# A change to a kernel

A Trainium2 kernel in raw Bass. Each change is traced through the code before it is run; then its result is given, and at the end why.

## The inputs

From the reference program:

~~~python
kernel_name = 'mk_vit_tower_d1_tok_img768_r4_37714f'
~~~

The reference program's inputs, by name, type and shape:

~~~text
x: float32 [64, 3, 112, 112]
L0_tok_ln1_g: float32 [3840]
L0_tok_ln1_b: float32 [3840]
L0_tok_w1: float32 [3840, 192]
L0_tok_b1: float32 [192]
L0_tok_ln2_g: float32 [960]
L0_tok_ln2_b: float32 [960]
L0_tok_w2: float32 [960, 192]
L0_tok_b2: float32 [192]
L0_attn_ln_g: float32 [192]
L0_attn_ln_b: float32 [192]
L0_attn_qw: float32 [192, 192]
L0_attn_qb: float32 [192]
L0_attn_kw: float32 [192, 192]
L0_attn_kb: float32 [192]
L0_attn_vw: float32 [192, 192]
L0_attn_vb: float32 [192]
L0_attn_inw: float32 [576, 192]
L0_attn_inb: float32 [576]
L0_attn_mow: float32 [192, 192]
L0_attn_mob: float32 [192]
L0_attn_ow: float32 [192, 192]
L0_attn_ob: float32 [192]
L0_ffn_norm1_w: float32 [192]
L0_ffn_norm1_b: float32 [192]
L0_ffn_qkv_w: float32 [576, 192]
L0_ffn_qkv_b: float32 [576]
L0_ffn_proj_w: float32 [192, 192]
L0_ffn_proj_b: float32 [192]
L0_ffn_norm2_w: float32 [192]
L0_ffn_norm2_b: float32 [192]
L0_ffn_w_gate: float32 [192, 8]
L0_ffn_W1: float32 [8, 192, 768]
L0_ffn_b1: float32 [8, 768]
L0_ffn_W2: float32 [8, 768, 192]
L0_ffn_b2: float32 [8, 192]
~~~

## The kernel

This version passes the check below. Parts that the changes do not touch are left out, as marked.

~~~python
from contextlib import ExitStack
import concourse.bass as bass
from concourse import mybir
F32 = mybir.dt.float32
BF16 = mybir.dt.bfloat16
I32 = mybir.dt.int32
U32 = mybir.dt.uint32
ALU = mybir.AluOpType
ACT = mybir.ActivationFunctionType
X = mybir.AxisListType.X
P = 128
B = 64
G = 7
T = G * G
D = 192
H2 = D // 2
# ... lines 17 to 23 left out
NA = 7 * B
NB = 6 * B
# ... lines 26 to 28 left out
ORDER = (0, 1, 2, 3, 4, 8, 9, 10, 5, 6, 7)
GELUS = ((48, 66), (0, 22), (22, 42), (42, 48))
POS = 66
FRONT = 0
STAT = 34
AH = 12
AHD = D // AH
NP = B // 2
E = 8
# ... lines 38 to 50 left out
C_ID = 0
# ... lines 52 to 56 left out
C_EPS = C_NH + 2
C_EI = C_EPS + 2
C_VAL = C_EI + E
# ... lines 60 to 62 left out
C_TRI = C_L8 + E * E
# ... lines 64 to 66 left out
NCONST = C_SC + 2
def run_slots(eng, n, depth, slot, unroll=2, start=0, stop=None):
    def at(t, k, u, full):
        def item(lag):
            if not full and not 0 <= t - lag < n:
                return None
            return (t - lag, (u - lag) % unroll, k + (u - lag) // unroll)
        return item
    first = -(-(depth - 1) // unroll)
    last = n // unroll
# ... lines 77 to 85 left out
class Windows:
    def __init__(self, nc, ctx, sb, sem, A, const, ones, xnT, wqkv, colg, mowT, owT, hall, base_d, pe1, pt1, pp, s):
        self.A = A
        self.mowR = sb("mowR", [P, H2])
        self.nc, self.const, self.ones, self.xnT, self.wqkv, self.colg, self.mowT, self.owT = nc, const, ones, xnT, wqkv, colg, mowT, owT
        self.hall, self.base_d, self.pe1, self.pt1, self.pp, self.s = hall, base_d, pe1, pt1, pp, s
# ... lines 92 to 110 left out
    def gpsimd(self, pool):
# ... lines 112 to 115 left out
        for h in range(2):
            nc.gpsimd.memset(self.accT[0:H2, h].rearrange("p i (m t) -> p (i m) t", m=2)[:, :, T:B], 0.0).then_inc(self.acc_pad, 1)
# ... lines 118 to 132 left out
    def tensor(self, pe, begin):
        nc, mm = self.nc, self.nc.tensor.matmul
        pe1, pt1, pp, stg = self.pe1, self.pt1, self.pp, self.stg
        ident = self.const[:, C_ID:C_ID + P]
# ... lines 137 to 139 left out
        def qkv(i, u, s):
            first = isinstance(i, int) and i == 0
            if isinstance(i, int) and 3 * i + s in (0, 3):
# ... lines 143 to 146 left out
            y = pp if first and s == 1 else pe1[:, b:b + 2]
# ... lines 148 to 153 left out
        def slot(item):
# ... lines 155 to 160 left out
            if c:
# ... lines 162 to 164 left out
                for h in range(2):
                    for s in range(3):
                        last = nc.tensor.transpose(pt1[:, h, s * P:(s + 1) * P], self.ob[:, s, h * LOW:h * LOW + P], ident)
# ... lines 168 to 183 left out
    def stage(self, act, i, u):
        if isinstance(i, int) and i < 2:
# ... lines 186 to 188 left out
        for h in range(2):
            src = self.xnT[:, h, FRONT + 6 * ORDER[i]:FRONT + 6 * ORDER[i] + 6, :].rearrange("p (w s) b -> p s w b", s=3)
            last = self.nc.scalar.activation(self.stg[0:H2, u, h].rearrange("p s (w b) -> p s w b", w=2), src, ACT.Copy)
        last.then_inc(self.stg_set, 1)
    def scalar(self, act, begin):
        nc = self.nc
        pe1, pt1, pp, gall, colg = self.pe1, self.pt1, self.pp, self.gall, self.colg
# ... lines 196 to 199 left out
        def qkv(i, u, s):
            if s == 0 and not (isinstance(i, int) and i < 2):
# ... lines 202 to 204 left out
            y = pp if isinstance(i, int) and i == 0 and s == 1 else pe1[:, b:b + 2]
            nc.scalar.activation(self.qkv[:, u, s].rearrange("p (n f) -> p n f", n=2), y[:, :, 0:288], ACT.Copy).then_inc(self.qkv_out, 1)
        def slot(item):
# ... lines 208 to 212 left out
            if b:
                i, u, _ = b
                act.wait_ge(self.w_sc, i + 1)
                nc.scalar.activation(self.ex[:], self.sc[:], ACT.Exp, scale=WHD ** -0.5).then_inc(self.w_ex, 1)
            if a and not (isinstance(a[0], int) and a[0] == NWT - 1):
# ... lines 218 to 221 left out
            if c:
                i, u, _ = c
                act.wait_ge(self.o_T, i + 1)
                nc.scalar.activation(self.oT[:], pt1[:, :, 0:3 * P], ACT.Copy).then_inc(self.o_out, 1)
# ... lines 226 to 229 left out
            if c:
                i, u, _ = c
                act.wait_ge(self.so_mm, i + 1)
                for m in range(2):
                    dst = gall[:, m, 6 * ORDER[i]:6 * ORDER[i] + 6, :].rearrange("p (w s) b -> p s w b", s=3)
                    last = nc.scalar.activation(dst, pp[0:H2, m, 0:3 * P].rearrange("p (s w b) -> p s w b", s=3, w=2),
                                                ACT.Identity, bias=colg[:, m, 2:3])
# ... lines 237 to 243 left out
    def pool_tokens(self, dve, src, dst, n):
        v, xnT = self.nc.vector, self.xnT
        out = xnT[:, :, dst:dst + n, :]
# ... lines 247 to 251 left out
        v.tensor_scalar(out, out, 1 / 3, None, ALU.mult)
    def vector(self, dve, begin):
# ... lines 254 to 258 left out
        def slot(item):
# ... lines 260 to 264 left out
            for a in range(3):
                v.tensor_tensor(prod[:, a], qkv[:, u, a:a + 1, 0:D].to_broadcast([P, 3, D]), qkv[:, u, :, D:2 * D], ALU.mult)
            dve.drain().then_inc(self.w_prod, 1)
            sc, ex, mx = self.sc, self.ex, self.mx
            v.tensor_reduce(sc[:].rearrange("p a b h -> p (a b h)"), prod[:].rearrange("p a b (h d) -> p (a b h) d", h=WH), X, ALU.add)
            dve.drain()
            v.tensor_reduce(mx[:], sc[:].rearrange("p a b h -> p a h b"), X, ALU.max)
            dve.drain()
            v.tensor_tensor(sc[:], sc[:], mx[:].unsqueeze(2).to_broadcast([P, 3, 3, WH]), ALU.subtract).then_inc(self.w_sc, 1)
            dve.wait_ge(self.w_ex, i + 1)
            v.tensor_reduce(mx[:], ex[:].rearrange("p a b h -> p a h b"), X, ALU.add)
            dve.drain()
            v.reciprocal(mx[:], mx[:])
            dve.drain()
            v.tensor_tensor(ex[:], ex[:], mx[:].unsqueeze(2).to_broadcast([P, 3, 3, WH]), ALU.mult)
            dve.drain()
            dve.wait_ge(self.w_o, i)
            for a in range(3):
                last = v.tensor_tensor(self.pv[:, a].rearrange("p b (h d) -> p b h d", h=WH),
                                       qkv[:, u, :, 2 * D:3 * D].rearrange("p b (h d) -> p b h d", h=WH),
                                       ex[:, a].unsqueeze(3).to_broadcast([P, 3, WH, WHD]), ALU.mult)
# ... lines 286 to 291 left out
        acc = self.accT[0:H2].rearrange("p h i (m t) -> p h t (i m)", m=2)
        dve.wait_ge(self.gelu_set, 1)
        for h in range(2):
            v.tensor_tensor(g12[:, h].rearrange("p (v u) b -> p v u b", u=5), gall[:, h, 48:63].rearrange("p (v u) b -> p v u b", u=5),
                            gall[:, h, 63:66].unsqueeze(2).to_broadcast([H2, 3, 5, B]), ALU.add)
# ... lines 297 to 299 left out
        for u in range(15):
            a, b = starts[u], starts[u + 1]
            dve.wait_ge(self.gelu_set, next(n + 1 for n in (1, 2, 3) if b - 2 < GELUS[n][1]))
            for lo, hi, src in (((0, 1, 0), (1, b, 0)) if u == 0 else ((a, b, a - 1),)):
                n = hi - lo
                last = v.tensor_tensor(acc[:, :, lo:hi], gall[:, :, src:src + n], g12[:, :, u:u + 1].to_broadcast([H2, 2, n, B]), ALU.add)
        last.then_inc(self.acc_set, 1)
    def sync(self, sp, bs_st, heads):
        for n in range(4):
            sp.wait_ge(bs_st[n], 112)
        for dst, src in ((self.mowT[:], self.A["mowT"]), (self.mowR[:], self.A["mowR"]), (self.owT[0:H2], self.A["owT"]), (self.owT[H2:H2 + 1, 1, :], self.A["ob"])):
            sp.dma_start(dst, src).then_inc(self.s["ow_ld"], 16)
        rows = self.base_d.rearrange("t (i q) d -> q t i d", q=2)
        for q in range(2):
            sp.dma_start(self.hall[q * B:q * B + T], rows[q, 0:T]).then_inc(self.s["base_ld"], 16)
            sp.dma_start(self.hall[q * B + T:(q + 1) * B], rows[q, 0:B - T]).then_inc(self.s["base_ld"], 16)
        sp.wait_ge(self.s["fold_out"], 2)
        sp.dma_start(self.accT[H2:H2 + 1, 1], self.ones[0:NP]).then_inc(self.acc_row, 16)
        sp.wait_ge(self.so_out, NWT)
        heads.load_weights(sp)
class Heads:
    def __init__(self, nc, ctx, sb, sem, A, const, ones, colg, x2, kbd, hall, wins, xs_d, yy_d, out, pe1, pt1, pp, s):
        self.nc, self.A, self.const, self.ones, self.colg, self.x2, self.kbd, self.hall = nc, A, const, ones, colg, x2, kbd, hall
        self.wins, self.xs_d, self.yy_d, self.out = wins, xs_d, yy_d, out
        self.pe1, self.pt1, self.pp, self.s = pe1, pt1, pp, s
# ... lines 325 to 332 left out
        self.st = sb("st", [P, 32])
        self.bn = sb("bn", [P, 2, 6])
        self.xh2 = sb("xh2", [P, D])
        self.xT2 = sb("xT2", [P, 2, P])
        self.qT = sb("qT", [P, 2, P])
        self.vbd = sb("vbd", [P, 2, 6, 2 * (AHD + 1)])
        self.pm = sb("pm", [P, AH, B])
        self.mx2 = sb("mx2", [P, AH])
        self.pT = sb("pT", [P, 6, P])
        self.on = sb("on", [P, D])
        self.onT = sb("onT", [P, 2, P])
        self.xn = sb("xn", [P, 2, D])
        self.xsrc = sb("xsrc", [P, 2, 2, DX])
        self.xnT2 = sb("xnT2", [P, 2, P])
# ... lines 347 to 349 left out
        self.idx = sb("idx", [P, 2])
        self.oh = sb("oh", [P, 2, E])
        self.ohs = sb("ohs", [P, E])
        self.acc = sb("acc", [P, E])
        self.t8 = sb("t8", [P, 3, E])
        self.df = sb("df", [P, 2])
        self.dst = sb("dst", [P, 2, 2], I32)
# ... lines 357 to 359 left out
        self.wqk = sb("wqk", [P, 2, 3 * D])
        self.wproj = sb("wproj", [P, 2, D])
        self.wgate = sb("wgate", [P, 2, E])
        self.n2 = sb("n2", [P, 2, 2])
# ... lines 364 to 374 left out
        self.yl = x2[:].rearrange("p (a i k) d -> p a i k d", a=4, i=4)
        self.a_var, self.a_r, self.a_x, self.a_xh, self.a_T, self.a_xT = sem("a_var"), sem("a_r"), sem("a_x"), sem("a_xh"), sem("a_T"), sem("a_xT")
        self.a_kk, self.a_qkv, self.a_q, self.a_v, self.a_k, self.b_s, self.b_sub = sem("a_kk"), sem("a_qkv"), sem("a_q"), sem("a_v"), sem("a_k"), sem("b_s"), sem("b_sub")
        self.b_ex, self.b_pT, self.b_pTo, self.b_pv, self.b_on = sem("b_ex"), sem("b_pT"), sem("b_pTo"), sem("b_pv"), sem("b_on")
        self.c_T, self.c_out, self.c_proj, self.c_var, self.c_r = sem("c_T"), sem("c_out"), sem("c_proj"), sem("c_var"), sem("c_r")
        self.c_x, self.c_nT, self.d_out, self.d_lg, self.d_oh = sem("c_x"), sem("c_nT"), sem("d_out"), sem("d_lg"), sem("d_oh")
        self.d_rank, self.d_eg, self.d_dst, self.d_src = sem("d_rank"), sem("d_eg"), sem("d_dst"), sem("d_src")
        self.pad_set, self.mix_mm, self.mix_out, self.hw_ld, self.init, self.tot, self.meta_set = sem("pad_set"), sem("mix_mm"), sem("mix_out"), sem("hw_ld"), sem("init"), sem("tot"), sem("meta_set")
# ... lines 383 to 385 left out
        self.scat = [sem("scat0"), sem("scat1")]
# ... lines 387 to 390 left out
    def store(self, eng, n, q):
        eng.wait_ge(self.o_set, n + 1)
        for half, lo, hi in PIECES:
            if half == q:
                dst = self.out.rearrange("(i q) t d -> q t i d", q=2)[q, lo:hi, 4 * n:4 * n + 4]
                eng.dma_start(dst, self.hall[q * B + lo:q * B + hi, 4 * n:4 * n + 4]).then_inc(self.o_st, 16)
    def area(self, g):
        bank = self.pt1[:, 1] if g % 2 == 0 else self.pe1[:, 3]
        return bank[:, 0:2 * D].rearrange("p (i d) -> p i d", i=2)
    def mix(self, pe, pieces):
        mm, accT, owT = self.nc.tensor.matmul, self.wins.accT, self.wins.owT
        for g in pieces:
            if g >= 2:
                pe.wait_ge(self.mix_out, g - 1)
            for n in range(2):
                mm(self.area(g)[:, n], accT[0:H2, 0, 2 * g + n], owT[0:H2, 0], start=True, stop=False)
                last = mm(self.area(g)[:, n], accT[:, 1, 2 * g + n], owT[:, 1], start=False, stop=True)
            last.then_inc(self.mix_mm, 1)
# ... lines 409 to 417 left out
    def pads(self, pool):
        for t in (self.wqk, self.wproj, self.wgate):
# ... lines 420 to 422 left out
    def gpsimd(self, pool):
        nc, st, g = self.nc, self.st, self.nc.gpsimd
# ... lines 425 to 428 left out
        eps, mhalf = self.const[:, C_EPS:C_EPS + 1], self.const[:, C_NH:C_NH + 1]
        def slot(item):
            a, c, d = item(0), item(3), item(7)
            if a:
# ... lines 433 to 435 left out
                g.tensor_tensor(st[:, 2:3], st[:, 1:2], eps, ALU.add)
                pool.drain()
                g.tensor_tensor(st[:, 2:3], st[:, 2:3], mhalf, ALU.pow)
                pool.drain()
                g.tensor_tensor(st[:, 3:4], st[:, 1:2], st[:, 2:3], ALU.mult)
                pool.drain()
                g.tensor_tensor(st[:, 3:4], st[:, 3:4], st[:, 2:3], ALU.mult)
                pool.drain()
                g.tensor_tensor(st[:, 3:4], st[:, 3:4], eps, ALU.add)
                pool.drain()
                g.tensor_tensor(st[:, 3:4], st[:, 3:4], mhalf, ALU.pow).then_inc(self.a_r, 1)
            if d:
                i, u, _ = d
                pool.wait_ge(self.d_src, i + 1)
                pool.wait_ge(self.d_dst, i + 1)
                g.tensor_copy(self.xsrc[:, u, :, D:DX], self.const[:, C_ROW:C_ROW + 2 * NP].rearrange("p (i k) -> p i k", k=2)[:, bass.ds(i, 1), :].rearrange("p o k -> p k o"))
                pool.drain()
                for k in range(2):
                    g.indirect_dma_start(self.xs_d[:, :], bass.IndirectOffsetOnAxis(ap=self.dst[:, u, k:k + 1], axis=0),
                                         self.xsrc[:, u, k], None, bounds_check=E * R - 1, oob_is_err=False).then_inc(self.scat[u], 16)
            if c:
                i = c[0]
                pool.wait_ge(self.c_var, i + 1)
                g.tensor_tensor(st[:, 8:9], st[:, 7:8], eps, ALU.add)
                pool.drain()
                g.tensor_tensor(st[:, 8:9], st[:, 8:9], mhalf, ALU.pow)
                pool.drain()
                g.tensor_scalar(st[:, 9:10], st[:, 6:7], st[:, 8:9], -1.0, ALU.mult, ALU.mult)
                pool.drain()
                g.tensor_copy(self.rn[:, bass.ds(i, 1), :].rearrange("p o k -> p (o k)"), st[:, 8:10]).then_inc(self.c_r, 1)
                rows = [t[:, bass.ds(i, 1), :].rearrange("p o d -> p (o d)") for t in (self.hall, self.x2)]
# ... lines 467 to 489 left out
    def clear(self, pool):
# ... lines 491 to 496 left out
        put(self.vbd[:], 0.0)
        put(self.vbd[0:T, :, :, AHD:AHD + 1], 1.0)
        put(self.vbd[B:B + T, :, :, 2 * AHD + 1:2 * AHD + 2], 1.0)
        put(self.acc[:], 0.0)
        g.tensor_copy(self.acc[0:1], self.const[0:1, C_ER:C_ER + E])
        pool.drain()
        for t in (self.xT2, self.onT, self.qT, self.xnT2):
            put(t[H2:P].rearrange("p a n -> p (a n)"), 0.0)
        put(self.kbd[H2:P].rearrange("p m h g t -> p (m h g t)"), 0.0)
        put(self.zero[:], 0.0)
        put(self.xT2[H2:H2 + 1, 1], 1.0)
        put(self.onT[H2:H2 + 1, 1], 1.0)
        put(self.zero[:, D:DX], float(FAR))
        pool.drain().then_inc(self.init, 2)
    def vector(self, dve):
        nc, v, st, const, hall, x2 = self.nc, self.nc.vector, self.st, self.const, self.hall, self.x2
        pe1, pp = self.pe1, self.pp
        dve.drain().then_inc(self.e_T, 2)
        dve.drain().then_inc(self.y_free, 2)
        dve.drain().then_inc(self.e_g, 4)
        dve.drain().then_inc(self.xs_used, 2)
        dve.wait_ge(self.s["base_ld"], 64)
        self.mixed(dve, range(2))
        dve.wait_ge(self.init, 2)
# ... lines 521 to 527 stand in the diff
                v.bn_stats(self.bn[:, 0], row(hall, n0))
            if n6 is not None:
                m8 = self.m8[:, item(6)[1]]
                if not isinstance(n6, int) or n6 > 1:
                    dve.wait_ge(self.d_eg, n6 - 1)
                dve.wait_ge(self.d_lg, n6 + 1)
                v.tensor_copy(lg[:], pe1[:, 3, 256:256 + E]).then_inc(self.d_lgo, 1)
            dve.drain()
            if n0 is not None:
                v.bn_aggr(st[:, 0:2], self.bn[:, 0]).then_inc(self.a_var, 1)
            if n2 is not None:
                dve.wait_ge(self.b_s, n2 + 1)
                sc = pe1[:, 0:2, 0:6 * T].rearrange("p n (h k) -> p n h k", h=6)
                v.tensor_reduce(self.mx2[:].rearrange("p (n h) -> p n h", n=2), sc, X, ALU.max)
            if n6 is not None:
                v.max(m8, lg[:])
            dve.drain()
            if n2 is not None:
                v.tensor_tensor(self.pm[:].rearrange("p (n h) k -> p n h k", n=2)[:, :, :, 0:T], sc,
                                self.mx2[:].rearrange("p (n h) -> p n h", n=2).unsqueeze(3).to_broadcast([P, 2, 6, T]),
                                ALU.subtract).then_inc(self.b_sub, 1)
            if n6 is not None:
                v.max_index(self.i8[:], m8, lg[:])
            dve.drain()
            if n6 is not None:
                v.tensor_copy(self.idx[:], self.i8[:, 0:2])
            if n1 is not None:
                dve.wait_ge(self.a_kk, n1 + 1)
                for m in range(2):
                    for h in range(2):
                        k = pp[0:H2, 1, h * P + m * B:h * P + m * B + T].unsqueeze(1).to_broadcast([H2, 6, T])
                        last = v.tensor_tensor(self.kbd[0:H2, m, h], k, const[0:H2, C_KM:C_KM + 6].unsqueeze(2).to_broadcast([H2, 6, T]), ALU.mult)
                last.then_inc(self.a_k, 1)
            if n0 is not None:
                dve.wait_ge(self.a_r, n0 + 1)
# ... lines 563 to 602 stand in the diff
        dve.drain().then_inc(self.tot, 1)
        dve.wait_ge(self.tot, 2)
        nf, mf = self.nf, self.mf
        cnt, cnt256, nt, cum = (nf[:, n] for n in range(4))
        ge = mf[:, 0].rearrange("p (j e) -> p j e", e=E)
        js, ers = const[:, C_J:C_J + NT], const[:, C_ER:C_ER + E]
        v.tensor_tensor(cnt, pe1[:, 3, 0:E], ers, ALU.subtract)
        dve.drain()
        v.tensor_scalar(cnt256, cnt, 1 / ROWS, None, ALU.mult)
        dve.drain()
        ng = NT // 2
        gt = mf[:, 1, 0:E * ng].rearrange("p (e m) -> p e m", e=E)
        v.tensor_tensor(gt, cnt256.unsqueeze(2).to_broadcast([P, E, ng]), js[:, 0:ng].unsqueeze(1).to_broadcast([P, E, ng]), ALU.is_gt)
        dve.drain()
        v.tensor_reduce(nt, gt, X, ALU.add)
        dve.drain()
        pr = mf[:, 2, 0:E * E].rearrange("p (e f) -> p e f", e=E)
        v.tensor_tensor(pr, const[:, C_L8:C_L8 + E * E].rearrange("p (e f) -> p e f", e=E), nt.unsqueeze(1).to_broadcast([P, E, E]), ALU.mult)
        dve.drain()
        v.tensor_reduce(cum, pr, X, ALU.add)
        dve.drain()
        v.tensor_tensor(ge, js.unsqueeze(2).to_broadcast([P, NT, E]), cum.unsqueeze(1).to_broadcast([P, NT, E]), ALU.is_ge)
        dve.drain()
        te, tl = mf[:, 3, 0:NT], mf[:, 4, 0:NT]
        v.tensor_reduce(te, ge, X, ALU.add)
        v.tensor_tensor(mf[:, 5].rearrange("p (j e) -> p j e", e=E), ge, nt.unsqueeze(1).to_broadcast([P, NT, E]), ALU.mult)
        dve.drain()
        v.tensor_reduce(tl, mf[:, 5].rearrange("p (j e) -> p j e", e=E), X, ALU.add)
# ... lines 631 to 633 left out
        v.tensor_scalar(tl, tl, float(ROWS), None, ALU.mult)
        dve.drain()
        v.scalar_tensor_tensor(tl, te, float(R), tl, ALU.mult, ALU.add)
# ... lines 637 to 645 left out
        v.reciprocal(g1, g1)
        dve.drain()
        v.tensor_tensor(g2, g1, self.egs[:], ALU.mult)
        for n in range(2):
            dve.wait_ge(self.scat[n], 16 * NP)
# ... lines 651 to 665 left out
                v.tensor_tensor(self.ys[:, u], pp[:, u, 0:D], self.b2s[:, bass.ds(e, 1), :].rearrange("p o d -> p (o d)"), ALU.add).then_inc(self.e_out, 1)
                dve.drain().then_inc(self.y_free, 1)
        run_slots(dve, NT, 5, expert)
        dve.wait_ge(self.res_set, NP)
        for n in range(NP // 4):
            dve.wait_ge(self.y_ld[n % 4], 32 * (n // 4) + 32)
            for i in range(4):
                m = 4 * n + i
                v.scalar_tensor_tensor(hall[:, m], self.yl[:, n % 4, i, 0], self.gates[:, m, 0:1], hall[:, m], ALU.mult, ALU.add)
            dve.drain()
            dve.wait_ge(self.y2_set, n + 1)
            v.tensor_tensor(hall[:, 4 * n:4 * n + 4], hall[:, 4 * n:4 * n + 4], self.yl[:, n % 4, :, 1], ALU.add).then_inc(self.o_set, 1)
    def scalar(self, act):
        nc, f, pe1, pt1, pp, colg = self.nc, self.nc.scalar.activation, self.pe1, self.pt1, self.pp, self.colg
        act.wait_ge(self.init, 2)
        def row(t, i):
            return t[:, bass.ds(i, 1), :].rearrange("p o d -> p (o d)")
        def col(i, k):
# ... lines 684 to 707 stand in the diff
                    f(self.pT[:, lo:hi].rearrange("p h n -> p (h n)"), pe1[:, k, 0:(hi - lo) * P], ACT.Copy).then_inc(self.b_pTo, 1)
# ... lines 709 to 714 stand in the diff
                last.then_inc(self.a_xT, 1)
            if n1 is not None:
                act.wait_ge(self.b_pv, n1)
                for m in range(2):
                    for e in range(2):
                        src = pp[m * B:m * B + T, 0, 256:256 + D].rearrange("p (h e d) -> p h e d", e=2, d=AHD)[:, :, e]
                        last = f(self.vbd[e * B:e * B + T, m, :, e * (AHD + 1):e * (AHD + 1) + AHD], src, ACT.Copy)
                last.then_inc(self.a_v, 1)
            if n6 is not None:
                u = item(6)[1]
                act.wait_ge(self.d_oh, n6 + 1)
                m8 = self.m8[:, u]
                f(self.egs[:, bass.ds(n6, 1)], m8[:, 0:1], ACT.Exp, bias=m8[:, 1:2], scale=-1.0).then_inc(self.d_eg, 1)
                act.wait_ge(self.scat[u], 32 * item(6)[2])
                f(self.xsrc[:, u, :, 0:D], self.x2[:, bass.ds(n6, 1), :].to_broadcast([P, 2, D]), ACT.Identity, bias=col(n6, 1), scale=col(n6, 0)).then_inc(self.d_src, 1)
        run_slots(act, NP, 8, slot)
        act.wait_ge(self.meta_set, 1)
        self.zero_tails(act, range(1, E, 2))
        def expert(item):
# ... lines 734 to 737 left out
            for h in range(2):
                last = f(self.xsT[:, h], pt1[:, u, h * ROWS:(h + 1) * ROWS], ACT.Identity, bias=self.n2[:, h, 1:2], scale=self.n2[:, h, 0:1])
            last.then_inc(self.e_xT, 1)
        def hidden(item):
# ... lines 742 to 747 left out
            for c in range(HC):
                last = f(self.hT[:, u, c], pe1[:, 2 * u + c % 2, (c // 2) * ROWS:(c // 2 + 1) * ROWS], ACT.Gelu, bias=self.b1[:, u, c:c + 1])
# ... lines 750 to 753 left out
            expert(item)
        run_slots(act, NT, 5, both)
        for n in range(NP // 4):
            act.wait_ge(self.y_ld[n % 4], 32 * (n // 4) + 32)
            for i in range(4):
                y = self.yl[:, n % 4, i, 1]
                last = f(y, y, ACT.Copy, scale=self.gates[:, 4 * n + i, 1:2])
            last.then_inc(self.y2_set, 1)
            if n:
                self.store(act, n - 1, 1)
        self.store(act, NP // 4 - 1, 1)
    def tensor(self, pe):
        nc, mm, T_, pe1, pt1, pp = self.nc, self.nc.tensor.matmul, self.nc.tensor.transpose, self.pe1, self.pt1, self.pp
        ident, const = self.const[:, C_ID:C_ID + P], self.const
        pe.wait_ge(self.wins.so_out, NWT)
        pe.wait_ge(self.wins.acc_row, 16)
        pe.wait_ge(self.wins.acc_set, 1)
# ... lines 771 to 814 stand in the diff
                pe.wait_ge(self.c_x, n5 + 1)
                pe.wait_ge(self.d_lgo, n5)
# ... lines 817 to 841 stand in the diff
                pe.wait_ge(self.a_xT, n0)
# ... lines 843 to 853 stand in the diff
        pe.wait_ge(self.tot, 1)
        mm(pe1[:, 3, 0:E], self.ones[:], self.acc[:], start=True, stop=True).then_inc(self.tot, 1)
        pe.wait_ge(self.meta_set, 1)
        def expert(item):
            if (b := item(2)):
                i, u, h = b
                pe.wait_ge(self.e_xT, i + 1)
                pe.wait_ge(self.e_wc, i + 1)
                def chunk(n):
                    return pe1[:, 2 * u + n % 2, (n // 2) * ROWS:(n // 2 + 1) * ROWS]
                for n in range(HC):
                    mm(chunk(n), self.w1[:, u, n * P:(n + 1) * P], self.xsT[:, n % 2], start=(n < 2), stop=False, skip_group_check=True)
                for n in range(HC):
                    r = slice(LOW, P) if n % 2 == 0 else slice(0, LOW)
                    last = mm(chunk(n), self.w1[r, u, HID + (n // 2) * P:HID + (n // 2 + 1) * P], self.xsT[r, 1 - n % 2], start=False, stop=True, skip_group_check=True)
                last.then_inc(self.e_h, 1)
            if (a := item(1)):
                i, u, h = a
                pe.wait_ge(self.e_w[u], 16 * h + 16)
                T_(pt1[:, u, 0:ROWS], self.xs[:, u, 0:P], ident)
                T_(pt1[:, u, ROWS:2 * ROWS], self.xs[:, u, LOW:D], ident).then_inc(self.e_T, 1)
# ... lines 875 to 884 left out
    def load_weights(self, sp):
        A = self.A
        sp.wait_ge(self.pad_set, 3)
        for dst, src in ((self.wqk[0:H2], A["qkvT"]), (self.wqk[H2:H2 + 1, 1], A["qkvb"]), (self.wproj[0:H2], A["projT"]),
                         (self.wproj[H2:H2 + 1, 1], A["projb"]), (self.wgate[0:H2], A["wgate"]), (self.n2[:], A["n2"])):
            sp.dma_start(dst, src).then_inc(self.hw_ld, 16)
    def sync(self, sp):
# ... lines 892 to 894 left out
        pad = self.yy_d.rearrange("(p i k) d -> p (i k) d", i=NP, k=2)[T:B]
        sp.dma_start(pad, self.zero[0:B - T, 0:D].unsqueeze(1).to_broadcast([B - T, 2 * NP, D])).then_inc(self.zero_st, 16)
        sp.wait_ge(self.mix_mm, NP // 2)
        for dst, src in ((self.w1s[:], A["W1"].rearrange("e p f -> p e f")), (self.w2s[:], A["W2"].rearrange("e p c d -> p e (c d)")),
                         (self.b1s[:], A["b1"].rearrange("e p c -> p e c")),
                         (self.b2s[:].rearrange("p e d -> p (e d)"), A["b2"].rearrange("e d -> (e d)").unsqueeze(0).to_broadcast([P, E * D]))):
            sp.dma_start(dst, src).then_inc(self.ew_ld, 16)
        sp.wait_ge(self.meta_set, 1)
        self.zero_tails(sp, range(0, E, 2))
        for n in range(2):
            sp.wait_ge(self.scat[n], 16 * NP)
# ... lines 906 to 917 left out
        def load(n):
            for lo, hi in ((0, B + T - 1), (B + T - 1, B + T)):
# ... lines 920 to 928 left out
def build(nc, A, out):
    ctx = ExitStack()
    with ctx:
# ... lines 932 to 939 left out
        base_d = dram("base_d", [2 * TT, B, D])
        xs_d = dram("xs_d", [NROW, DX])
        yy_d = dram("yy_d", [NP * P * 2, D])
        const = sb("const", [P, NCONST])
        ones = sb("ones", [P, P])
        ident = const[:, C_ID:C_ID + P]
# ... lines 946 to 948 left out
        x2 = sb("x2", [P, NP, D], to=e2)
        kbd = sb("kbd", [P, 2, 2, 6, T], to=e2)
        e2.close()
        xnT = sb("xnT", [H2, 2, FRONT + POS, B])
# ... lines 953 to 986 left out
        pe1 = ps("pe1", [P, 4, 512])
        pt1 = ps("pt1", [P, 2, 512])
        pp = ps("pp", [P, 2, 512])
# ... lines 990 to 1009 left out
        wins = Windows(nc, ctx, sb, sem, A, const, ones, xnT, wqkv, colg, mowT, owT, hall, base_d, pe1, pt1, pp, s)
        heads = Heads(nc, ctx, sb, sem, A, const, ones, colg, x2, kbd, hall, wins, xs_d, yy_d, out, pe1, pt1, pp, s)
# ... lines 1012 to 1017 left out
        eps_col = const[:, C_EPS:C_EPS + 1]
        def minus_half(n):
            return const[:, C_NH:C_NH + n]
        def back(r, pos, lag):
            if pos >= lag:
                return r, pos - lag
            return None if isinstance(r, int) and r == 0 else (r - 1, pos + 7 - lag)
        def number(tile):
            return 7 * tile[0] + tile[1]
        def is_last(tile):
            return isinstance(tile[0], int) and tile == (3, 3)
        def tiles(eng, slot, lags, hook):
            for pos in range(7):
                slot(lambda lag, pos=pos: back(0, pos, lag))
            with eng.Fori(1, 3) as r:
                for pos in range(7):
                    slot(lambda lag, pos=pos, r=r: back(r, pos, lag))
            for pos in range(4 + lags):
                if pos == 5:
                    hook()
                def at(lag, pos=pos):
                    tile = back(3, pos, lag)
# ... lines 1040 to 1042 left out
        def _(sp):
            sp.dma_start(const[:], A["consts"]).then_inc(c_ld, 16)
# ... lines 1045 to 1047 left out
            for dst, src in ((w2[:], A["w2"]), (trow[:], A["tok_b"]), (colg[:], A["cols"])):
                sp.dma_start(dst, src).then_inc(w_ld, 16)
# ... lines 1050 to 1083 left out
            for dst, src in ((inw, A["inw"]), (qkw, A["qkw"]), (inb, A["inb"])):
                sp.dma_start(dst, src).then_inc(w_ld2, 16)
# ... lines 1086 to 1090 left out
        def _(act):
# ... lines 1092 to 1099 left out
            def store(tile):
# ... lines 1101 to 1104 left out
                else:
                    for q in range(2):
                        act.dma_start(base_d[bass.ds(t0 + q * dt, 1)].rearrange("t b d -> (t b) d"),
                                      bs[q * B:(q + 1) * B, k]).then_inc(bs_st[k], 16)
            def put_T(tile):
# ... lines 1110 to 1112 left out
                for h in range(2):
                    src = pt1[0:H2, tile[1] % 2, h * P:(h + 1) * P].rearrange("p (t b) -> p t b", t=2)
                    for q in range(1 if dt == 1 else 2):
                        dst = xnT[:, h, bass.ds(FRONT + t0 + q * dt, 3 - dt if dt == 1 else 1), :]
                        last = nc.scalar.activation(dst, src if dt == 1 else src[:, q:q + 1, :], ACT.Identity,
                                                    bias=colg[:, h, 1:2], scale=colg[:, h, 0:1])
                last.then_inc(xh_out, 1)
            def stats(idx, b):
                act.wait_ge(stat_mm, idx + 1)
                nc.scalar.activation(rs[0:STAT, b], pp[0:STAT, 0, 0:NB], ACT.Copy)
                nc.scalar.activation(rs[B:B + STAT, b], pp[0:STAT, 0, B:NA], ACT.Copy).then_inc(stat_out, 1)
            def fold():
                act.wait_ge(fold_mm, 1)
                for h in range(2):
                    rows = slice(0, H2 + h)
                    nc.scalar.activation(wqkv[rows, h, 0:2 * D], pp[rows, h, 0:2 * D], ACT.Copy)
                    nc.scalar.activation(wqkv[rows, h, 2 * D:3 * D], pe1[rows, 0, h * D:(h + 1) * D], ACT.Copy).then_inc(fold_out, 1)
# ... lines 1130 to 1134 left out
            def slot(at):
                if (tile := at(0)):
# ... lines 1137 to 1139 left out
                    if isinstance(r, int) and r == 3:
# ... lines 1141 to 1151 left out
                if (tile := at(2)) and not is_last(tile):
                    n, k = number(tile), tile[1] % 4
                    act.wait_ge(bs_set, n + 1)
                    nc.scalar.activation(xh[:, k], xh[:, k], ACT.Copy, scale=st1[:, k, 11:12]).then_inc(xh_set, 1)
                    store(tile)
                if (tile := at(3)) and not is_last(tile):
                    put_T(tile)
                    if isinstance(tile[0], int) and tile == (3, 0):
# ... lines 1160 to 1165 left out
        def _(pool):
            nc.gpsimd.memset(ones[:], 1.0).then_inc(ones_set, 1)
            nc.gpsimd.memset(rs[:], 0.0).then_inc(rs_set, 1)
            def add_squares(u, b, a):
                pool.wait_ge(sq_half, 2 * u + a + 1)
                if b < 2:
                    dst = sqs[:, b, a]
                    src = [sqt[:, c * NA:(c + 1) * NA] for c in range(KC)]
                else:
                    dst = sq6[:, 2 * a:2 * a + 2]
                    halves = sqt[:, 0:2 * KC * P].rearrange("p (q c n) -> p q c n", q=2, c=KC)
                    src = [halves[:, :, c] for c in range(KC)]
                nc.gpsimd.tensor_tensor(dst, src[0], src[1], ALU.add)
                for c in range(2, KC):
                    pool.drain()
                    last = nc.gpsimd.tensor_tensor(dst, dst, src[c], ALU.add)
# ... lines 1182 to 1187 left out
            def roots(n, k):
                st = st1[:, k]
                pool.wait_ge(hvar_set, n + 1)
                nc.gpsimd.tensor_tensor(st[:, 10:11], st[:, 9:10], eps_col, ALU.add)
                pool.drain()
                nc.gpsimd.tensor_tensor(st[:, 10:11], st[:, 10:11], minus_half(1), ALU.pow)
                pool.drain()
                nc.gpsimd.tensor_tensor(st[:, 11:12], st[:, 9:10], st[:, 10:11], ALU.mult)
                pool.drain()
                nc.gpsimd.tensor_tensor(st[:, 11:12], st[:, 11:12], st[:, 10:11], ALU.mult)
                pool.drain()
                nc.gpsimd.tensor_tensor(st[:, 11:12], st[:, 11:12], eps_col, ALU.add)
                pool.drain()
                nc.gpsimd.tensor_tensor(st[:, 11:12], st[:, 11:12], minus_half(1), ALU.pow).then_inc(hvar_r, 1)
# ... lines 1202 to 1205 left out
            def slot(at):
                if (tile := at(0)):
                    r, pos = tile
                    if isinstance(r, int) and r == 3:
# ... lines 1210 to 1224 left out
        def _(dve):
# ... lines 1226 to 1229 left out
            g5 = gb[:, 0, 0:30].rearrange("p (s c) -> p s c", s=5).unsqueeze(3)
            dve.wait_ge(w1_ld[4], 16)
            v.tensor_tensor(cw1, w1[:, 4], g5[:, 4].to_broadcast([P, KC, D]), ALU.mult)
            for q in range(4):
                dve.wait_ge(w1_ld[q], 16)
                v.tensor_tensor(wm[:, q, :, 0:D], w1[:, q], g5[:, q].to_broadcast([P, KC, D]), ALU.mult)
# ... lines 1236 to 1269 left out
            def slot(at):
                t0, t1, t2 = at(0), at(1), at(2)
                if t0:
# ... lines 1273 to 1280 left out
                    st, y = st1[:, pos % 4], pe1[:, pos % 4]
# ... lines 1282 to 1284 left out
                if t1:
                    n1, k1 = number(t1), t1[1] % 4
                    s1, y1, h1 = st1[:, k1], pe1[:, k1], bs[:, k1]
                    mean1 = s1[:, 0:4].rearrange("p (a c) -> p a c", a=2)[:, :, 0]
                    dve.wait_ge(var_r, n1 + 1)
                    v.scalar_tensor_tensor(s1[:, 6:8], mean1, -1.0, s1[:, 12:14], ALU.mult, ALU.mult)
                    v.tensor_tensor(s1[:, 4:6], s1[:, 12:14], const[:, C_SIX:C_SIX + 2], ALU.mult)
                if t2:
                    n2, k2 = number(t2), t2[1] % 4
                    s2, h2 = st1[:, k2], bs[:, k2]
                    dve.wait_ge(hvar_r, n2 + 1)
# ... lines 1296 to 1319 left out
                if t1:
                    v.scalar_tensor_tensor(h1, y1[:, 256:256 + D], s1[:, 5:6], h1, ALU.mult, ALU.add).then_inc(tok_free, 1)
# ... lines 1322 to 1324 left out
                if t0:
                    v.tensor_scalar(st[:, 4:6], st[:, 4:6], 0.0, EPS, ALU.max, ALU.add).then_inc(var_set, 1)
# ... lines 1327 to 1334 left out
                if t1:
                    v.bn_stats(bn1[:], h1)
                    dve.drain()
                    v.bn_aggr(s1[:, 8:10], bn1[:]).then_inc(hvar_set, 1)
# ... lines 1339 to 1346 left out
        def _(pe):
# ... lines 1348 to 1359 left out
            def biases():
                pe.wait_ge(sums_set, 1)
                row = [ident[0:2, n:n + 1].to_broadcast([2, P]) for n in range(2)]
# ... lines 1363 to 1367 left out
                mm(pp[:, 1, 256:256 + D], row[0], sums[:, 1], start=True, stop=True).then_inc(bias_mm, 1)
            def fold():
# ... lines 1370 to 1372 left out
                for h in range(2):
                    for g in range(3):
                        dst = pp[0:H2, h, g * D:(g + 1) * D] if g < 2 else pe1[0:H2, 0, h * D:(h + 1) * D]
                        for m in range(2):
                            mm(dst, qkw[:, m, g, h * H2:(h + 1) * H2], inw[:, m, g], start=(m == 0), stop=(m == 1), skip_group_check=True)
                for g in range(3):
                    dst = pp[H2:H2 + 1, 1, g * D:(g + 1) * D] if g < 2 else pe1[H2:H2 + 1, 0, D:2 * D]
# ... lines 1380 to 1383 left out
            def tokens(n, b, j0, k, unit, parts="mw"):
                y = pe1[:, k]
                def cell(q, c):
                    if b == 2:
                        return x6[:, q, c]
                    n0 = (j0 + q % 2) * B
                    return xm[:, b, q // 2, c, n0:n0 + P]
                def cell_squares(q):
                    if b == 2:
                        return sq6[:, q]
                    n0 = (j0 + q % 2) * B
                    return sqs[:, b, q // 2, n0:n0 + P]
                def wave(rows, col, q):
                    if b == 2:
                        return col[:, q * P:(q + 1) * P]
                    n0 = (q // 2) * NA + (j0 + q % 2) * B if q < 4 else 2 * NA + (q - 4) * NB + j0 * B
                    return rows[:, b, n0:n0 + P]
                def unit_stats():
                    u, idx = unit[0], unit[2]
# ... lines 1403 to 1431 left out
                if b < 2:
# ... lines 1433 to 1435 left out
                    mm(stat, rs[0:B + STAT, b, j0 * B:j0 * B + P], const[0:B + STAT, C_SC:C_SC + 2], start=True, stop=True).then_inc(tok_mm, 1)
# ... lines 1437 to 1476 left out
def lay_out(inputs):
# ... lines 1478 to 1551 left out
    n2 = np.stack([f["L0_ffn_norm2_w"], f["L0_ffn_norm2_b"]], 1)
# ... lines 1553 to 1606 left out
~~~

## The check

Each version is built for the chip and then run in the instruction-level simulator with its race detector on. The run must end, and the outputs must be finite and agree with the reference within bounds. A version can fail by a data race, a semaphore race, a deadlock, NaN or inf, wrong values, a read of memory that it has not written, or a refusal by the build. The simulator fills memory that was never written with NaN and refuses most reads of bytes that still belong to an earlier tile.

## Change 1, to the kernel above

~~~diff
--- before.py
+++ after.py
@@ -521,7 +521,7 @@
         def row(t, i):
             return t[:, bass.ds(i, 1), :].rearrange("p o d -> p (o d)")
         def slot(item):
-            n0, n1, n2, n3, n6 = (item(lag) and item(lag)[0] for lag in (0, 1, 2, 3, 6))
+            n0, n1, n2, n3, n6, n7 = (item(lag) and item(lag)[0] for lag in (0, 1, 2, 3, 6, 7))
             lg = self.lg
             dve.drain()
             if n0 is not None:
@@ -563,40 +563,39 @@
                 v.tensor_scalar(row(x2, n0), row(hall, n0), st[:, 0:1], st[:, 2:3], ALU.subtract, ALU.mult).then_inc(self.a_x, 1)
                 if isinstance(n0, int) and n0 < 5:
                     self.mixed(dve, [3 * n0 + 1, 3 * n0 + 2] if n0 else [2, 3])
-            if n3 is not None:
-                dve.wait_ge(self.c_r, n3)
-                dve.wait_ge(self.c_proj, n3 + 1)
-                v.tensor_tensor(row(x2, n3), row(x2, n3), pe1[:, 2, 256:256 + D], ALU.add)
-            dve.drain()
-            if n6 is not None:
-                v.tensor_tensor(self.oh[:], const[:, C_EI:C_EI + E].unsqueeze(1).to_broadcast([P, 2, E]),
-                                self.idx[:].unsqueeze(2).to_broadcast([P, 2, E]), ALU.is_equal)
-            if n3 is not None:
-                v.bn_stats(self.bn[:, 1], row(x2, n3))
-            dve.drain()
-            if n6 is not None:
-                v.tensor_tensor(self.ohs[:], self.oh[:, 0], self.oh[:, 1], ALU.add).then_inc(self.d_oh, 1)
-            if n3 is not None:
-                v.bn_aggr(st[:, 6:8], self.bn[:, 1]).then_inc(self.c_var, 1)
-            o = pe1[:, 0, 0:AH * (AHD + 1)].rearrange("p (h d) -> p h d", h=AH)
-            if n2 is not None:
-                dve.wait_ge(self.b_pv, n2 + 1)
-                v.reciprocal(self.mx2[:], o[:, :, AHD:AHD + 1].rearrange("p h o -> p (h o)"))
-            dve.drain()
-            if n2 is not None:
-                dve.wait_ge(self.c_T, n2)
-                v.tensor_tensor(self.on[:].rearrange("p (h d) -> p h d", h=AH), o[:, :, 0:AHD],
-                                self.mx2[:].unsqueeze(2).to_broadcast([P, AH, AHD]), ALU.mult).then_inc(self.b_on, 1)
-            if n6 is not None:
-                dve.wait_ge(self.d_rank, n6 + 1)
+            if n7 is not None:
+                u, h = item(7)[1:]
+                dve.wait_ge(self.d_rank, n7 + 1)
                 t = self.t8
                 v.tensor_tensor(t[:, 1:3], self.oh[:], self.pt1[:, 1:2, 0:E].to_broadcast([P, 2, E]), ALU.mult)
                 v.tensor_tensor(self.acc[:], self.acc[:], self.ohs[:], ALU.add)
                 dve.drain()
                 v.tensor_reduce(self.df[:], t[:, 1:3], X, ALU.add)
+            if n6 is not None:
+                v.tensor_tensor(self.oh[:], const[:, C_EI:C_EI + E].unsqueeze(1).to_broadcast([P, 2, E]),
+                                self.idx[:].unsqueeze(2).to_broadcast([P, 2, E]), ALU.is_equal)
+            dve.drain()
+            if n7 is not None:
+                dve.wait_ge(self.scat[u], 32 * h)
+                v.tensor_scalar(self.dst[:, u], self.df[:], const[:, C_VAL + 1:C_VAL + 2], None, ALU.add).then_inc(self.d_dst, 1)
+            if n6 is not None:
+                v.tensor_tensor(self.ohs[:], self.oh[:, 0], self.oh[:, 1], ALU.add).then_inc(self.d_oh, 1)
+            if n3 is not None:
+                dve.wait_ge(self.c_r, n3)
+                dve.wait_ge(self.c_proj, n3 + 1)
+                v.tensor_tensor(row(x2, n3), row(x2, n3), pe1[:, 2, 256:256 + D], ALU.add)
                 dve.drain()
-                dve.wait_ge(self.scat[item(6)[1]], 32 * item(6)[2])
-                v.tensor_scalar(self.dst[:, item(6)[1]], self.df[:], const[:, C_VAL + 1:C_VAL + 2], None, ALU.add).then_inc(self.d_dst, 1)
+                v.bn_stats(self.bn[:, 1], row(x2, n3))
+                dve.drain()
+                v.bn_aggr(st[:, 6:8], self.bn[:, 1]).then_inc(self.c_var, 1)
+            o = pp[:, 1, 256:256 + AH * (AHD + 1)].rearrange("p (h d) -> p h d", h=AH)
+            if n2 is not None:
+                dve.wait_ge(self.b_pv, n2 + 1)
+                v.reciprocal(self.mx2[:], o[:, :, AHD:AHD + 1].rearrange("p h o -> p (h o)"))
+                dve.drain()
+                dve.wait_ge(self.c_T, n2)
+                v.tensor_tensor(self.on[:].rearrange("p (h d) -> p h d", h=AH), o[:, :, 0:AHD],
+                                self.mx2[:].unsqueeze(2).to_broadcast([P, AH, AHD]), ALU.mult).then_inc(self.b_on, 1)
             if isinstance(n0, int) and 0 < n0 < 5:
                 self.mixed(dve, [3 * n0 + 3])
         run_slots(dve, NP, 8, slot)
@@ -684,24 +683,21 @@
             return self.rn[:, bass.ds(i, 1), k:k + 1].rearrange("p o k -> p (o k)")
         def slot(item):
             n0, n1, n2, n3, n4, n5, n6 = (item(lag) and item(lag)[0] for lag in (0, 1, 2, 3, 4, 5, 6))
-            if n3 is not None:
-                act.wait_ge(self.c_T, n3 + 1)
-                act.wait_ge(self.c_proj, n3)
-                f(self.onT[0:H2], pe1[0:H2, 2, 0:2 * P].rearrange("p (h n) -> p h n", h=2), ACT.Copy).then_inc(self.c_out, 1)
             if n2 is not None:
                 act.wait_ge(self.b_sub, n2 + 1)
                 f(self.pm[:, :, 0:T], self.pm[:, :, 0:T], ACT.Exp, scale=AHD ** -0.5).then_inc(self.b_ex, 1)
-            if n4 is not None:
-                act.wait_ge(self.c_r, n4 + 1)
-                f(self.xn[:, item(4)[1]], row(self.x2, n4), ACT.Identity, bias=col(n4, 1), scale=col(n4, 0)).then_inc(self.c_x, 1)
-            if n1 is not None:
-                act.wait_ge(self.a_qkv, n1 + 1)
-                f(self.qT[0:H2], pp[0:H2, 0, 0:2 * P].rearrange("p (h n) -> p h n", h=2), ACT.Copy).then_inc(self.a_q, 1)
             if n5 is not None:
                 act.wait_ge(self.c_nT, n5 + 1)
                 for h in range(2):
                     last = f(self.xnT2[0:H2, h], pe1[0:H2, 3, h * P:(h + 1) * P], ACT.Identity, bias=colg[:, h, 6:7], scale=colg[:, h, 5:6])
                 last.then_inc(self.d_out, 1)
+            if n3 is not None:
+                act.wait_ge(self.c_T, n3 + 1)
+                act.wait_ge(self.c_proj, n3)
+                f(self.onT[0:H2], pe1[0:H2, 2, 0:2 * P].rearrange("p (h n) -> p h n", h=2), ACT.Copy).then_inc(self.c_out, 1)
+            if n1 is not None:
+                act.wait_ge(self.a_qkv, n1 + 1)
+                f(self.qT[0:H2], pp[0:H2, 0, 0:2 * P].rearrange("p (h n) -> p h n", h=2), ACT.Copy).then_inc(self.a_q, 1)
             if n2 is not None:
                 for k, (lo, hi) in enumerate(((4, 6), (0, 4))):
                     act.wait_ge(self.b_pT, 2 * n2 + k + 1)
@@ -709,6 +705,10 @@
             if n0 is not None:
                 act.wait_ge(self.a_x, n0 + 1)
                 f(self.xh2[:], self.x2[:, bass.ds(n0, 1), :].rearrange("p o d -> p (o d)"), ACT.Copy, scale=self.st[:, 3:4]).then_inc(self.a_xh, 1)
+            if n4 is not None:
+                act.wait_ge(self.c_r, n4 + 1)
+                f(self.xn[:, item(4)[1]], row(self.x2, n4), ACT.Identity, bias=col(n4, 1), scale=col(n4, 0)).then_inc(self.c_x, 1)
+            if n0 is not None:
                 act.wait_ge(self.a_T, n0 + 1)
                 for h in range(2):
                     last = f(self.xT2[0:H2, h], pt1[0:H2, 0, h * P:(h + 1) * P], ACT.Identity, bias=colg[:, h, 4:5], scale=colg[:, h, 3:4])
@@ -771,44 +771,20 @@
         self.mix(pe, range(2))
         pe.wait_ge(self.init, 2)
         def slot(item):
-            n0, n1, n2, n3, n5, n6 = (item(lag) and item(lag)[0] for lag in (0, 1, 2, 3, 5, 6))
+            n0, n1, n2, n3, n5, n7 = (item(lag) and item(lag)[0] for lag in (0, 1, 2, 3, 5, 7))
             if n2 is not None:
                 pe.wait_ge(self.a_q, n2 + 1)
                 pe.wait_ge(self.a_k, n2 + 1)
-                pe.wait_ge(self.b_on, n2)
                 for m in range(2):
                     for h in range(2):
                         last = mm(pe1[m * B:(m + 1) * B, h, 0:6 * T], self.qT[:, h, m * B:(m + 1) * B],
                                   self.kbd[:, m, h].rearrange("p h k -> p (h k)"), start=True, stop=True)
                 last.then_inc(self.b_s, 1)
-            if n3 is not None:
-                pe.wait_ge(self.b_on, n3 + 1)
-                pe.wait_ge(self.c_var, n3)
-                for h in range(2):
-                    last = T_(pe1[0:H2, 2, h * P:(h + 1) * P], self.on[:, h * H2:(h + 1) * H2], ident)
-                last.then_inc(self.c_T, 1)
-            if n1 is not None:
-                if isinstance(n1, int) and n1 == 0:
-                    pe.wait_ge(self.hw_ld, 16 * 6)
-                pe.wait_ge(self.a_xT, n1 + 1)
-                pe.wait_ge(self.a_v, n1)
-                pe.wait_ge(self.a_k, n1)
-                for g in range(2):
-                    for m in range(2):
-                        for h in range(2):
-                            last = mm(pp[0:H2, g, m * P:(m + 1) * P], self.wqk[:, h, g * D + m * H2:g * D + (m + 1) * H2],
-                                      self.xT2[:, h], start=(h == 0), stop=(h == 1))
-                last.then_inc(self.a_kk, 1)
-            if n3 is not None:
-                pe.wait_ge(self.c_out, n3 + 1)
-                mm(pe1[:, 2, 256:256 + D], self.onT[:, 0], self.wproj[:, 0], start=True, stop=False)
-                mm(pe1[:, 2, 256:256 + D], self.onT[:, 1], self.wproj[:, 1], start=False, stop=True).then_inc(self.c_proj, 1)
-            if n1 is not None:
-                for h in range(2):
-                    last = mm(pp[:, 0, 256:256 + D], self.xT2[:, h], self.wqk[:, h, 2 * D:3 * D], start=(h == 0), stop=(h == 1))
-                last.then_inc(self.a_qkv, 1)
-            if isinstance(n0, int) and n0 < 5:
-                self.mix(pe, [3 * n0 + 1, 3 * n0 + 2] if n0 else [2, 3])
+            if n7 is not None:
+                pe.wait_ge(self.d_oh, n7 + 1)
+                pe.wait_ge(self.d_dst, n7)
+                mm(pt1[:, 1, 0:E], self.ones[:], self.acc[:], start=True, stop=False)
+                mm(pt1[:, 1, 0:E], const[:, C_TRI:C_TRI + P], self.ohs[:], start=False, stop=True).then_inc(self.d_rank, 1)
             if n5 is not None:
                 if isinstance(n5, int) and n5 == 0:
                     pe.wait_ge(self.mix_out, NP // 2)
@@ -817,25 +793,57 @@
                 for h in range(2):
                     last = T_(pe1[0:H2, 3, h * P:(h + 1) * P], self.xn[:, item(5)[1], h * H2:(h + 1) * H2], ident)
                 last.then_inc(self.c_nT, 1)
+            if n1 is not None:
+                if isinstance(n1, int) and n1 == 0:
+                    pe.wait_ge(self.hw_ld, 16 * 6)
+                pe.wait_ge(self.a_xT, n1 + 1)
+                pe.wait_ge(self.a_v, n1)
+                pe.wait_ge(self.a_k, n1)
+                if not isinstance(n1, int) or n1 > 1:
+                    pe.wait_ge(self.b_on, n1 - 1)
+                for g in range(2):
+                    for m in range(2):
+                        for h in range(2):
+                            last = mm(pp[0:H2, g, m * P:(m + 1) * P], self.wqk[:, h, g * D + m * H2:g * D + (m + 1) * H2],
+                                      self.xT2[:, h], start=(h == 0), stop=(h == 1))
+                last.then_inc(self.a_kk, 1)
+            if n3 is not None:
+                pe.wait_ge(self.b_on, n3 + 1)
+                pe.wait_ge(self.c_var, n3)
+                for h in range(2):
+                    last = T_(pe1[0:H2, 2, h * P:(h + 1) * P], self.on[:, h * H2:(h + 1) * H2], ident)
+                last.then_inc(self.c_T, 1)
+            if n1 is not None:
+                for h in range(2):
+                    last = mm(pp[:, 0, 256:256 + D], self.xT2[:, h], self.wqk[:, h, 2 * D:3 * D], start=(h == 0), stop=(h == 1))
+                last.then_inc(self.a_qkv, 1)
+            if isinstance(n0, int) and n0 < 5:
+                self.mix(pe, [3 * n0 + 1, 3 * n0 + 2] if n0 else [2, 3])
+            if n5 is not None:
+                pe.wait_ge(self.d_out, n5 + 1)
+                for h in range(2):
+                    last = mm(pe1[:, 3, 256:256 + E], self.xnT2[:, h], self.wgate[:, h], start=(h == 0), stop=(h == 1))
+                last.then_inc(self.d_lg, 1)
             if n2 is not None:
                 pe.wait_ge(self.b_ex, n2 + 1)
                 for part in ((4, 5), (0, 1, 2, 3)):
                     for n in part:
                         last = T_(pe1[:, 1 - n // 4, (n % 4) * P:(n % 4 + 1) * P], self.pm[:, 2 * n:2 * n + 2].rearrange("p h k -> p (h k)"), ident)
                     last.then_inc(self.b_pT, 1)
-            if n5 is not None:
-                pe.wait_ge(self.d_out, n5 + 1)
-                for h in range(2):
-                    last = mm(pe1[:, 3, 256:256 + E], self.xnT2[:, h], self.wgate[:, h], start=(h == 0), stop=(h == 1))
-                last.then_inc(self.d_lg, 1)
+            if n3 is not None:
+                pe.wait_ge(self.c_out, n3 + 1)
+                mm(pe1[:, 2, 256:256 + D], self.onT[:, 0], self.wproj[:, 0], start=True, stop=False)
+                mm(pe1[:, 2, 256:256 + D], self.onT[:, 1], self.wproj[:, 1], start=False, stop=True).then_inc(self.c_proj, 1)
             if n2 is not None:
                 pe.wait_ge(self.a_v, n2 + 1)
+                if n1 is not None:
+                    pe.wait_ge(self.a_k, n1 + 1)
                 w = 2 * (AHD + 1)
                 for k, part in enumerate(((4, 5), (0, 1, 2, 3))):
                     pe.wait_ge(self.b_pTo, 2 * n2 + k + 1)
                     for n in part:
                         for m in range(2):
-                            last = mm(pe1[m * B:(m + 1) * B, 0, n * w:(n + 1) * w], self.pT[:, n, m * B:(m + 1) * B], self.vbd[:, m, n], start=True, stop=True)
+                            last = mm(pp[m * B:(m + 1) * B, 1, 256 + n * w:256 + (n + 1) * w], self.pT[:, n, m * B:(m + 1) * B], self.vbd[:, m, n], start=True, stop=True)
                 last.then_inc(self.b_pv, 1)
             if n0 is not None:
                 pe.wait_ge(self.a_xh, n0 + 1)
@@ -843,11 +851,6 @@
                 for h in range(2):
                     last = T_(pt1[0:H2, 0, h * P:(h + 1) * P], self.xh2[:, h * H2:(h + 1) * H2], ident)
                 last.then_inc(self.a_T, 1)
-            if n6 is not None:
-                pe.wait_ge(self.d_oh, n6 + 1)
-                pe.wait_ge(self.d_dst, n6)
-                mm(pt1[:, 1, 0:E], self.ones[:], self.acc[:], start=True, stop=False)
-                mm(pt1[:, 1, 0:E], const[:, C_TRI:C_TRI + P], self.ohs[:], start=False, stop=True).then_inc(self.d_rank, 1)
             if isinstance(n0, int) and 0 < n0 < 5:
                 self.mix(pe, [3 * n0 + 3])
         run_slots(pe, NP, 8, slot)
~~~

### Trace

1. Hunks in the diff's order.
   - DVE slot header: adds `n7`.
   - DVE body: the rank, `acc` and `dst` block moves from lag 6 to lag 7 (`t8`, `oh`, `ohs`, `acc`, `df`, `dst`, `scat`, `d_dst`). The `n3` block moves below it. `o` moves from `pe1` bank 0 to `pp` bank 1, columns 256 up.
   - ACT body: reorders `c_out`, `d_out`, `a_q`, and moves `c_x` between `a_xh` and `a_xT`.
   - PE body: `n6` becomes `n7` and moves early. It drops `wait_ge(self.b_on, n2)`, adds `b_on` at `n1 - 1` and `a_k` at `n1 + 1`, interleaves `n3` and `n1`, and sends the `o` matmuls to `pp`.
   - PE tail: the old `n6` block is removed.

2. Does the order deadlock? In one slot PE runs b_s, d_rank, c_nT, a_kk, c_T, a_qkv, d_lg, b_pT, c_proj, b_pv, a_T. DVE runs d_lgo, a_var, b_sub, a_k, a_x, d_dst, d_oh, c_var, b_on. ACT runs b_ex, d_out, c_out, a_q, b_pTo, a_xh, c_x, a_xT, a_v, d_eg, d_src.
   - PE's `a_k, n1 + 1` needs `a_kk`, issued earlier by PE.
   - `d_out` needs `c_nT`, and `c_out` needs `c_T`; both come earlier on PE.
   - ACT's `a_v` waits `b_pv >= n1`, the tile of this slot's lag 2, and PE reaches that without this slot's `a_v`.
   - Pool does `a_r` first, then waits `d_src` (previous slot) and `d_dst`. DVE reaches `d_dst` after `a_r` and `d_rank`; then Pool takes `c_var`.

   Every edge points backward, so no cycle appears.

3. First trips and the tail. At t=7, n7=0: PE waits `d_oh >= 1` (set at t=6) and `d_dst >= 0`. At a middle trip t=12, n7=5: `d_oh >= 6`, `d_dst >= 5`. At t=38, n7=31, inside depth 8 for 32 items. `item(7)[1:]` gives u=n7%2 and h=n7//2. `wait_ge(self.scat[u], 32 * h)` therefore asks that all earlier tiles of that `u` have scattered, two DMAs of 16 each. Counts agree.

4. Is the new home of `o` legal and free? `pp[:, 1, 256:460]` holds 12*17 = 204 columns, inside one 512-column bank. Bank 1 also holds the K product in columns 0:256, which DVE reads for `kbd`.
   - The `o` write waits `a_k >= n1 + 1`, so that read is finished.
   - The next K write waits `b_on >= n1 - 1`. At t=4, n1=3 this is 2, so tile 1 (n3), whose `o` was read in the previous slot, is covered. For n1=0 and 1 there is no earlier `o`.
   - When `n1` is None, `b_on, n3 + 1` still precedes the next `o`.

   The Trainium skill's PSUM page says that a start flag clears bits over a bank's written quadrants and leaves the data. The finished groups here need no more accumulation, so the shared bank is safe.

5. The removed `wait_ge(self.b_on, n2)` guarded `o` in `pe1` bank 0. That bank now carries only scores and the pT transposes. Their readers are DVE (before `b_ex`) and ACT (`b_pTo`, waited before the `o` matmuls), so the removal closes.

6. Other reorderings.
   - Bank 3 of `pe1`: `c_nT` waits `d_lgo >= n5`, and the gate product waits `d_out`.
   - Bank 2 waits `c_var >= n3`, then `c_out`.
   - `pt1` bank 1: `d_rank` for tile n waits `d_dst >= n`, and DVE raises that after its PSUM read. `mix` in that bank ends at n0=4, before t=7.
   - `xn[u]` is rewritten after ACT itself waited on `c_nT` of tile n-2.

7. Same-engine hazards in the DVE body. For n7, `acc` reads `ohs` and `t` reads `oh`; the block's inner `dve.drain()` precedes `oh` being overwritten for n6. `df` is followed by the outer drain before `dst`. `oh` to `ohs` is also separated by that outer drain. The `n3` chain and the `mx2` chain carry their own drains.

8. That leaves `idx`. The producer is `v.tensor_copy(self.idx[:], self.i8[:, 0:2])` under `n6`. Its consumer is `v.tensor_tensor(self.oh[:], ... self.idx[:] ..., ALU.is_equal)`. Formerly an unconditional `dve.drain()` stood directly before the consumer. Now what stands between them? The `n1` block has `wait a_kk` and four `kbd` multiplies. The `n0` block has `wait a_r` and one `x2` op, then comes the `n7` block, whose drain is inside `if n7 is not None`.
   - Middle trip t=12: n7=5, the inner drain runs, so the pair is ordered.
   - Tail: n6 present implies n7 present, so it is ordered too.
   - t=6: n6=0 and lag 7 gives -1, so `item(7)` is None and no drain executes. This trip does exist: `first` is ceil(7/2)=4 pairs, so t=0..7 run as prologue trips with out-of-range items None.

9. Can another line close t=6? `mixed` runs only for n0 < 5, and n0 is 6. The waits there are `a_kk >= 6` and `a_r >= 7`. `a_kk` comes from PE, whose n1=5 waits rest on `a_xT`, `a_v >= 5`, `a_k >= 5` and `b_on >= 4`; all depend on DVE work of the previous slot or earlier. `a_r` follows `a_var`, raised earlier in this slot before `idx` is written. Neither carries completion of the `idx` copy. The copy itself increments nothing.

10. Does issue order suffice? The Trainium skill's VectorE page warns that the pipeline flush between ops does not make a same-engine read-after-write safe. It measures that one intervening op removes the stale read on hardware. Five ops intervene here, so the numbers probably come out right. That is timing rather than a declared order, and the printed code puts a drain on such pairs. A race detector that counts completions only through drains and semaphores would see `idx` written and read with nothing ordering them.

11. Weighing. Deadlock, bank reuse, counts and shapes all close. The one open place is `idx` at t=6, met on every schedule because it is a missing drain on a fixed trip. The forecast is a data race on `idx` between the copy and the `is_equal`. The remaining doubt is whether the detector credits the five intervening operations.

Verdict before the run: it fails with a data race (chance of passing: 20 in 100).

### Result

The version failed with a data race.

~~~text
RaceCondition: Single-core race (core 0)
READ(idx) without proper synchronization with prior op WRITE(idx) which is DVE instruction #691, but this READ is only synchronized with DVE instructions through #690.
Prior Instruction I-3911 : DVE TensorCopy out=[dt.float32@idx_set:[[2, 128], [1, 2]]] in=[dt.uint32@i8_set:[[8, 128], [1, 2]]] 
Current Instruction I-3919 : DVE TensorTensor out=[dt.float32@oh_set:[[16, 128], [1, 16]]] in=[dt.float32@const_set+154:[[690, 128], [0, 2], [1, 8]], dt.float32@idx_set:[[2, 128], [1, 2], [0, 8]]] op=AluOpType.is_equal 
~~~

## Trying a fix

Step 8 found it: WRITE(idx), DVE instruction #691, I-3911, is the copy from `i8`; READ(idx), I-3919, is the `is_equal`, synchronized only through #690. The first trip with `n6` but no `n7` needs a drain, placed directly before the reader so that no other condition governs it.

~~~diff
--- before.py
+++ after.py
@@ -573,4 +573,5 @@
                 v.tensor_reduce(self.df[:], t[:, 1:3], X, ALU.add)
             if n6 is not None:
+                dve.drain()
                 v.tensor_tensor(self.oh[:], const[:, C_EI:C_EI + E].unsqueeze(1).to_broadcast([P, 2, E]),
                                 self.idx[:].unsqueeze(2).to_broadcast([P, 2, E]), ALU.is_equal)
~~~

Every trip that builds `oh` now drains DVE after the `idx` copy, including the trip with `n6` equal to 0 and `n7` None. The drain adds no semaphore count, no wait and no storage, so it closes no cycle. The other moved pairs, `df` to `dst`, `oh` to `ohs`, and the `n3` and `mx2` chains, keep their drains. The remaining risk is a later race that this first report hid, such as one resting on left-out Pool or PE waits. Chance of passing: 86 in 100.

The patched version passed the check.

The run confirms that a drain directly ahead of the `is_equal` closes the race and that no second fault shows in the simulator; the patched version was not run on a chip. The patch puts a real ordering between the copy and the read, as the check demands; whether a chip needs it was not tested. On trips with `n7` the inner drain already ordered `idx`, so there the new one is extra. The printed code shows no other place to mend.

## Why change 1 failed

The deciding rule is the checker's: a DVE read after a DVE write needs a drain or a semaphore that carries the write's completion, and later DVE operations count for nothing. Before the change, the unconditional `dve.drain()` after the `n3` addition stood directly ahead of the read and ran on every trip.

On a chip, the VectorE page measures stale same-engine reads only without an intervening op, and one intervening DVE op removed them. Five intervene here, so likely only the checker objects (not run).

The trace in hindsight. Steps 8 and 9 decided it, and they hold: the conditional drain is skipped at t=6, and neither `a_kk >= 6` nor `a_r >= 7` implies that the `idx` copy completed. The result settles the doubt in steps 10 and 11: the detector gives no credit for the five intervening operations. The prologue length in step 8 rests partly on left-out lines of `run_slots`, though the formula for `first`, which gives 4, is printed. No second fault was named, and the patched version adds only one drain.

To carry over. When a pipelined DVE block is reordered, check for each same-engine write and read that a drain, or a wait on a semaphore that carries the write's completion, stands between them on every trip that runs both, especially the prologue trip where the consumer's lag is active but the lag guarding the drain is not.
